# A change to a kernel

A Trainium2 kernel in raw Bass. Each change is traced through the code before it is run; then its result is given, and at the end why.

## The inputs

The reference program's inputs, by name, type and shape:

~~~text
L0_attn_x: float32 [4, 512, 256]
L0_attn_Wqkv: float32 [768, 256]
L0_attn_b_qkv: float32 [768]
L0_attn_Wout: float32 [256, 256]
L0_attn_b_out: float32 [256]
L0_ffn_lut: float32 [16]
L0_ffn_gate_idx: int32 [688, 256]
L0_ffn_up_idx: int32 [688, 256]
L0_ffn_down_idx: int32 [256, 688]
L1_attn_Wq: float32 [256, 256]
L1_attn_Wk: float32 [256, 64]
L1_attn_Wv: float32 [256, 64]
L1_attn_Wproj: float32 [256, 256]
L1_ffn_shared_w1: float32 [2, 256, 176]
L1_ffn_shared_b1: float32 [2, 176]
L1_ffn_shared_w2: float32 [2, 176, 256]
L1_ffn_shared_b2: float32 [2, 256]
L1_ffn_routed_w1: float32 [16, 256, 176]
L1_ffn_routed_b1: float32 [16, 176]
L1_ffn_routed_w2: float32 [16, 176, 256]
L1_ffn_routed_b2: float32 [16, 256]
L1_ffn_centroids: float32 [16, 256]
L1_ffn_bias: float32 [16]
~~~

## The kernel

This version passes the check below. Parts that the changes do not touch are left out, as marked.

~~~python
from contextlib import ExitStack
import numpy as np
import concourse.bass as bass
from concourse import mybir
F32 = mybir.dt.float32
F32R = mybir.dt.float32r
BF16 = mybir.dt.bfloat16
I32 = mybir.dt.int32
ACT = mybir.ActivationFunctionType
ALU = mybir.AluOpType
AX = mybir.AxisListType
P = 128
BATCHES = 4
SEQ = 512
D = 256
DH = D // P
TT = SEQ // P
TILES = BATCHES * TT
EPS = 1e-5
HEADS = 16
HD = D // HEADS
KV = 4
FF = 688
FT = -(-FF // P)
FW = [min(P, FF - P * m) for m in range(FT)]
LUT = 16
NS, NR, EF, TOPK = 2, 16, 176, 4
RT = NR * EF // P
ST = -(-NS * EF // P)
MT = RT + ST
MW = [P] * RT + [min(P, NS * EF - P * m) for m in range(ST)]
MORDER = list(range(RT, MT)) + list(range(RT))
# ... lines 33 to 39 stand in the diff
def hi_lo(x):
    u = np.asarray(x, np.float32)
    m, e = np.frexp(u.astype(np.float64))
    hi = np.ldexp(np.round(m * 4096) / 4096, e).astype(np.float32)
    return hi, (u - hi).astype(np.float32)
def constants():
    c = {}
    c["c_ident"] = np.eye(P, dtype=np.float32)
    q = np.arange(P)
# ... lines 49 to 54 left out
    place = np.zeros((P, 4, HEADS // 4, P), np.float32)
# ... lines 56 to 65 left out
    m = np.arange(1, HEADS + 1, dtype=np.float32) * np.float32(8.0 / HEADS)
    slopes = (np.float32(1.0) / np.float32(2.0) ** m).astype(np.float32)
    s_hi, s_lo = hi_lo(slopes * np.float32(4.0))
    qx = np.zeros((P, HEADS), np.float32)
# ... lines 70 to 82 left out
def kernel_program(nc, t, out):
    with ExitStack() as top:
        def sb(ctx, name, shape, dt=F32):
            return ctx.enter_context(nc.sbuf_tensor(name, shape, dt))
        def sem(name):
            return top.enter_context(nc.semaphore(name))
        PS = top.enter_context(nc.psum_tensor("PS", [P, 8, 512], F32))
        X = sb(top, "X", [P, TILES, D])
# ... lines 91 to 117 left out
        def ln_stats_dve(dve, b, g):
            for j in range(TT):
                dve.bn_stats(LST[:, j, :], X[:, bass.ds(b * TT + j, 1), :]).then_inc(ln_stats, 1)
            m_even, v_even, m_odd, v_odd = (LST[:, :, k] for k in (1, 2, 4, 5))
            dve.wait_ge(ln_stats, g * TT + TT)
            dve.tensor_tensor(LTMP[:, 0, :], m_even, m_odd, ALU.subtract).then_inc(ln_parts, 1)
# ... lines 124 to 136 left out
        def ln_norm_dve(dve, b, g, par):
            dve.wait_ge(ln_rstd, g + 1)
            for j in range(TT):
                dve.tensor_scalar(XN[:, par, j, :], X[:, bass.ds(b * TT + j, 1), :], LMEAN[:, j:j + 1],
                                  LRS[:, j:j + 1], ALU.subtract, ALU.mult).then_inc(xn_ready, 1)
        def ln_transpose_pe(pe, g, par, banks):
            pe.wait_ge(xn_ready, g * TT + TT)
            for f in range(DH):
                for j in range(TT):
                    mm = pe.transpose(PS[:, banks[f], j * P:(j + 1) * P],
                                      XN[:, par, j, f * P:(f + 1) * P], IDENT[:])
                mm.then_inc(xt_done, 1)
        def ln_hi_act(act, g, par, banks):
            for f in range(DH):
                act.wait_ge(xt_done, g * DH + f + 1)
                act.activation(XH[:, par, f, :], PS[:, banks[f], :], ACT.Copy).then_inc(xh_ready, 1)
        def ln_lo_dve(dve, g, par, banks):
            for f in range(DH):
                dve.wait_ge(xh_ready, g * DH + f + 1)
                dve.tensor_tensor(XL[:, par, f, :], PS[:, banks[f], :], XH[:, par, f, :].bitcast(F32),
                                  ALU.subtract).then_inc(xl_ready, 1)
        def three_passes(pe, psum, w_hi, w_lo, x_hi, x_lo, start, stop):
            pe.matmul(psum, w_hi, x_hi, start=start, stop=False)
            pe.matmul(psum, w_lo, x_hi, start=False, stop=False)
            return pe.matmul(psum, w_hi, x_lo, start=False, stop=stop)
# ... lines 162 to 164 left out
        ms = {n: sem("m_" + n) for n in (
            "raw0", "raw1", "raw2", "raw3", "w_hi", "w_lo", "const", "bs_sum", "sel", "zero", "ct_hi", "ct_lo",
            "b2_hi", "b2_lo", "logits", "scores", "gate_steps", "g2", "gt", "gt_ready",
            "hid", "gbc", "relu", "h", "hh", "hl", "h_used", "xn_added")}
        a0 = {n: sem("a0_" + n) for n in ATT_SEMS}
        a1 = {n: sem("a1_" + n) for n in ATT_SEMS}
        def start_sync(sp):
            for q in (a0["row"], a1["row"]):
                sp.sem_inc(q, ONE)
            sp.dma_start(IDENT[:], t["c_ident"]).then_inc(ident_in, 16)
        def start_pool(pool):
            for q in (fs["hl"], ms["hl"], a0["ctx_lo"], a1["ctx_lo"]):
                pool.sem_inc(q, ONE)
            pool.memset(MHALF[:], -0.5).then_inc(ready, 1)
            pool.wait_ge(ready, 1)
        def start_dve(dve):
            for q in (x_updated, fs["h"], ms["h"], a0["smax"], a0["x"], a1["smax"], a1["x"]):
                dve.sem_inc(q, ONE)
# ... lines 183 to 185 left out
        def start_pe(pe):
            for q in (y_done, fs["h_used"], ms["h_used"], a0["pv"], a1["pv"]):
                pe.sem_inc(q, ONE)
            pe.wait_ge(ident_in, 16)
        def start_act(act):
            for q in (y_copied, fs["silu"], ms["relu"], a0["exp"], a1["exp"], a0["pv_copied"], a1["pv_copied"]):
                act.sem_inc(q, ONE)
            for b in range(BATCHES):
                act.dma_start(X[:, b * TT:(b + 1) * TT, :],
                              t["L0_attn_x"][b].rearrange("(j p) d -> p j d", p=P)).then_inc(ins, 16)
        def ring(s, n, k, depth):
            return ONE + s * n + max(k - depth + 1, 0)
        def next_batch(i, u):
            return 2 * i + 1 if u == 0 else 2 - 2 * i
        def epilogue_copy_act(act, e, bias):
            act.wait_ge(y_done, ONE + e * DH + 1)
            if bias is None:
                act.activation(YS[:, 0, :], PS[:, 6, :], ACT.Copy).then_inc(y_copied, 1)
            else:
                act.activation(YS[:, 0, :], PS[:, 6, :], ACT.Identity, bias=bias[:, 0:1]).then_inc(y_copied, 1)
        def epilogue_copy_dve(dve, e, bias):
            dve.wait_ge(y_done, ONE + e * DH + 2)
# ... lines 208 to 211 left out
        def epilogue_transpose_pe(pe, e, g, follows=True):
            pe.wait_ge(y_copied, ONE + e * DH + DH)
# ... lines 214 to 221 left out
        def epilogue_add_dve(dve, e, b):
            for jj in range(2):
                dve.wait_ge(yt_done, e * 2 + jj + 1)
                xs = X[:, bass.ds(b * TT + 2 * jj, 2), :]
                dve.scalar_tensor_tensor(out=xs, in0=PS[:, jj, :].rearrange("p (j d) -> p j d", j=2), scalar=0.5,
                                         in1=xs, op0=ALU.mult, op1=ALU.add).then_inc(x_updated, 1)
        def ffn_weights(keep):
            WG = sb(keep, "WGU", [P, 2, 2, DH, FF], F32R)
            WD = sb(keep, "WD", [P, 2, FT, D], F32R)
            with ExitStack() as ctx:
# ... lines 232 to 246 left out
                with nc.Block() as block:
                    @block.sync
                    def _(sp):
                        sp.dma_start(LB[:], t["L0_ffn_lut"].partition_broadcast(P)).then_inc(fs["lut"], 16)
                        start_sync(sp)
                        full = (FT - 1) * P
                        for gu, (name, s_) in enumerate((("L0_ffn_gate_idx", "idx_gate"), ("L0_ffn_up_idx", "idx_up"))):
                            sp.dma_start(IX[:, gu, 0:FT - 1, :],
                                         t[name][0:full, :].rearrange("(o p) d -> p o d", p=P)).then_inc(fs[s_], 16)
                            sp.dma_start(IX[0:FF - full, gu, FT - 1, :], t[name][full:FF, :]).then_inc(fs[s_], 16)
                        sp.dma_start(IXD[:], t["L0_ffn_down_idx"].rearrange("(h p) f -> p h f", p=P)).then_inc(fs["idx_down"], 16)
# ... lines 258 to 280 left out
                    def _(dve):
                        start_dve(dve)
                        for n in range(len(units)):
                            make_masks(dve, n, range(POOL_FROM), fs["masks_dve"])
                            if n == 0:
                                for k in range(LUT):
                                    dve.wait_ge(fs["diag_hi"], k + 1)
                                    dve.scalar_tensor_tensor(out=DHL[:, k, 1, :], in0=IDENT[:], scalar=LB[:, k:k + 1],
                                                             in1=DHL[:, k, 0, :].bitcast(F32), op0=ALU.mult,
                                                             op1=ALU.subtract).then_inc(fs["diag_lo"], 1)
# ... lines 291 to 316 left out
                    def _(act):
# ... lines 318 to 320 left out
                        for k in range(LUT):
                            act.activation(DHL[:, k, 0, :], IDENT[:], ACT.Copy,
                                           scale=LB[:, k:k + 1]).then_inc(fs["diag_hi"], 1)
                        for n in range(len(units)):
                            for i, (cols, w, orows, dst) in enumerate(sums(n)):
                                q = 2 * n + i
                                act.wait_ge(fs["sums"], q + 1)
                                act.activation(dst, PS[0:orows, 2 + q % 4, 0:2 * w].rearrange("p (a n) -> p a n", a=2),
                                               ACT.Copy).then_inc(fs["sums_used"], 1)
# ... lines 330 to 332 left out
        def ffn_phase(phase, occ, WG, WD, e0):
            with ExitStack() as ctx:
# ... lines 335 to 345 left out
                def _(pe):
                    for i, u, b, s, e, g in steps(pe):
# ... lines 348 to 357 left out
                        def down(m):
                            w = FW[m]
                            pe.wait_ge(fs["hl"], ONE + s * FT + m + 1)
# ... lines 361 to 368 left out
                        pe.wait_ge(y_copied, ONE + e * DH)
# ... lines 370 to 373 left out
                        pe.wait_ge(x_updated, ONE + e * 2)
# ... lines 375 to 378 left out
                def _(act):
                    for i, u, b, s, e, g in steps(act):
# ... lines 381 to 385 left out
                        def hi(m):
                            act.wait_ge(fs["h"], ONE + s * FT + m + 1)
                            if m >= 2:
                                act.wait_ge(fs["h_used"], ONE + s * (FT - 1) + m - 1)
                            else:
                                act.wait_ge(y_done, ONE + e * DH)
                            act.activation(HH[0:FW[m], m % 2, :], HF[0:FW[m], m % 2, :], ACT.Copy).then_inc(fs["hh"], 1)
                        for m in range(FT):
                            if m >= 1:
                                hi(m - 1)
                            silu(m)
                        hi(FT - 1)
# ... lines 398 to 400 left out
                def _(dve):
                    for i, u, b, s, e, g in steps(dve):
                        nb = next_batch(i, u)
                        for m in range(FT):
                            w = FW[m]
                            dve.wait_ge(fs["silu"], ONE + s * FT + m + 1)
# ... lines 407 to 418 left out
                def _(pool):
                    for i, u, b, s, e, g in steps(pool):
                        for m in range(FT):
                            w = FW[m]
                            pool.wait_ge(fs["hh"], s * FT + m + 1)
                            pool.tensor_tensor(HL[0:w, m % 2, :], HF[0:w, m % 2, :], HH[0:w, m % 2, :].bitcast(F32),
                                               ALU.subtract).then_inc(fs["hl"], 1)
                            if m == 0:
                                ln_rstd_pool(pool, g + 1)
        def moe_phase(phase, occ, e0):
            with ExitStack() as ctx:
# ... lines 430 to 433 left out
                W = mb("W", [P, MT, 2, DH * P + D], F32R)
# ... lines 435 to 457 left out
                LAST = 4 * len(PHASES) - 1
                CONST = 5 * 16
                @block.sync
                def _(sp):
                    for k in range(MT):
                        if k >= RING:
                            sp.wait_ge(ms["w_lo"], occ * MT + k - RING + 1)
                        sp.dma_start(WRAW[:, k % RING, :], t["m_w"][k]).then_inc(ms[f"raw{k % RING}"], 16)
# ... lines 466 to 469 left out
                def _(act):
                    for dst, name in ((CR, "m_centroids"), (B1, "m_b1"), (B2R, "m_b2"), (BS2, "m_bs2")):
                        act.dma_start(dst[:], t[name]).then_inc(ms["const"], 16)
                    act.dma_start(RB[:], t["L1_ffn_bias"].partition_broadcast(P)).then_inc(ms["const"], 16)
# ... lines 474 to 477 left out
                    def gates_in(r):
                        act.wait_ge(ms["gt"], r + 1)
                        act.activation(GT[:, r % 2, :], PS[:, 1, :], ACT.Copy).then_inc(ms["gt_ready"], 1)
                    def split_hi(k):
                        m = MORDER[k]
                        act.wait_ge(ms[f"raw{k % RING}"], raw_loads(k))
                        act.activation(W[:, m, 0, :], WRAW[:, k % RING, :], ACT.Copy).then_inc(ms["w_hi"], 1)
                    for b, par, s, e, g in STEPS:
# ... lines 486 to 496 left out
                        def hi(k):
                            m, w = MORDER[k], MW[MORDER[k]]
                            if m >= RT:
                                act.wait_ge(ms["relu"], ONE + s * MT + k + 1)
                            else:
                                act.wait_ge(ms["h"], ONE + s * RT + k - ST + 1)
                            if k >= 2:
                                act.wait_ge(ms["h_used"], ring(s, MT - 1, k, 2))
                            else:
                                act.wait_ge(y_done, ONE + e * DH)
                            act.activation(HH[0:w, k % 2, :], HF[0:w, k % 2, :], ACT.Copy).then_inc(ms["hh"], 1)
                        if b == 0:
                            split_hi(0)
                            act.wait_ge(ms["const"], occ * CONST + CONST)
                            act.activation(CT[:, 0, :, :], CR[:], ACT.Copy).then_inc(ms["ct_hi"], 1)
                            split_hi(1)
                            act.activation(B2[:, 0, :], B2R[:], ACT.Copy).then_inc(ms["b2_hi"], 1)
                        for k in range(MT):
# ... lines 515 to 519 left out
                            if k >= 1:
                                hi(k - 1)
                            if k == ST and b == 0:
                                gates_in(s)
                            if k == 13 and g < LAST:
                                ln_hi_act(act, g + 1, 1 - par, (0, 1))
# ... lines 526 to 529 left out
                        hi(MT - 1)
                        epilogue_copy_act(act, e, BS)
                @block.gpsimd
                def _(pool):
                    pool.wait_ge(ms["zero"], 3 * occ + 3)
                    pool.dma_start(SEL[0:2 * NR, :, :].rearrange("p m c -> p (m c)"), t["c_sel"]).then_inc(ms["sel"], 16)
                    for b, par, s, e, g in STEPS:
                        def split_lo(k):
                            m = MORDER[k]
                            pool.wait_ge(ms["w_hi"], occ * MT + k + 1)
                            pool.tensor_tensor(W[:, m, 1, :], WRAW[:, k % RING, :], W[:, m, 0, :].bitcast(F32),
                                               ALU.subtract).then_inc(ms["w_lo"], 1)
# ... lines 542 to 544 left out
                        for k in range(MT):
# ... lines 546 to 549 left out
                            pool.tensor_tensor(HL[0:w, k % 2, :], HF[0:w, k % 2, :], HH[0:w, k % 2, :].bitcast(F32),
                                               ALU.subtract).then_inc(ms["hl"], 1)
# ... lines 552 to 554 left out
                def _(dve):
                    for dst, v in ((SEL[:].bitcast(F32), 0.0), (SC[:, :, NR:], PAD), (G2[:].bitcast(F32), 0.0)):
                        dve.memset(dst, v).then_inc(ms["zero"], 1)
                    dve.wait_ge(ms["ct_hi"], occ + 1)
                    dve.tensor_tensor(CT[:, 1, :, :], CR[:], CT[:, 0, :, :].bitcast(F32), ALU.subtract).then_inc(ms["ct_lo"], 1)
                    dve.wait_ge(ms["const"], CONST * (occ + 1))
                    dve.tensor_tensor(BS[:], BS2[:, 0, :], BS2[:, 1, :], ALU.add).then_inc(ms["bs_sum"], 1)
                    dve.wait_ge(ms["b2_hi"], occ + 1)
                    dve.tensor_tensor(B2[:, 1, :], B2R[:], B2[:, 0, :].bitcast(F32), ALU.subtract).then_inc(ms["b2_lo"], 1)
                    dve.wait_ge(ms["zero"], 3 * occ + 3)
# ... lines 565 to 580 left out
                    def gate_values(r):
# ... lines 582 to 589 left out
                        link(dve.tensor_reduce(GS[:, 0, :], GK[:], AX.X, ALU.add))
# ... lines 591 to 596 left out
                        dve.tensor_tensor(G2[:, :, NR:2 * NR], GK[:], G2[:, :, 0:NR].bitcast(F32),
                                          ALU.subtract).then_inc(ms["g2"], 1)
                    for b, par, s, e, g in STEPS:
# ... lines 600 to 605 left out
                        for r in range(RT):
                            k = ST + r
                            dve.wait_ge(ms["relu"], ONE + s * MT + k + 1)
# ... lines 609 to 612 left out
                            if g < LAST:
                                if r == 2:
                                    ln_stats_dve(dve, (b + 1) % BATCHES, g + 1)
                                if r == 4:
                                    ln_norm_dve(dve, (b + 1) % BATCHES, g + 1, 1 - par)
                                if r == 11:
                                    ln_lo_dve(dve, g + 1, 1 - par, (0, 1))
                            if r == 7:
                                xs = X[:, b * TT:(b + 1) * TT, :]
                                dve.scalar_tensor_tensor(out=xs, in0=XN[:, par, :, :], scalar=0.5, in1=xs,
# ... lines 623 to 632 left out
                def _(pe):
                    for b, par, s, e, g in STEPS:
# ... lines 635 to 639 left out
                        def router(r, par):
                            for j in range(TT):
                                tok = slice(j * P, (j + 1) * P)
                                for f in range(DH):
                                    dst = PS[:, 0, j * NR:(j + 1) * NR]
                                    for n, (x_, c_) in enumerate(((XH, 0), (XL, 0), (XH, 1))):
                                        mm = pe.matmul(dst, x_[:, par, f, tok], CT[:, c_, f, :],
# ... lines 647 to 653 left out
                        def up(k):
                            m, w = MORDER[k], MW[MORDER[k]]
                            if b == 0:
                                pe.wait_ge(ms["w_lo"], occ * MT + k + 1)
                            pe.wait_ge(ms["relu"], ring(s, MT, k, 2))
                            for f in range(DH):
                                cols = slice(f * P, f * P + w)
                                mm = three_passes(pe, PS[0:w, 2 + k % 2, :], W[:, m, 0, cols], W[:, m, 1, cols],
                                                  XH[:, par, f, :], XL[:, par, f, :], f == 0, f == DH - 1)
                            mm.then_inc(ms["hid"], 1)
                        def down(k):
                            m, w = MORDER[k], MW[MORDER[k]]
                            pe.wait_ge(ms["hl"], ONE + s * MT + k + 1)
                            for f in range(DH):
                                cols = slice(DH * P + f * P, DH * P + (f + 1) * P)
                                mm = three_passes(pe, PS[:, 6 + f, :], W[0:w, m, 0, cols], W[0:w, m, 1, cols],
# ... lines 670 to 675 left out
                        for k in range(MT):
                            up(k)
                            if k == 0 and b == 0:
                                pe.wait_ge(ms["ct_lo"], occ + 1)
                                pe.wait_ge(x_updated, ONE + e * 2)
                                router(s, par)
# ... lines 682 to 692 left out
                            if k == 12 and g < LAST:
                                pe.wait_ge(x_updated, ONE + e * 2)
                                ln_transpose_pe(pe, g + 1, 1 - par, (0, 1))
                            if k == 15 and b < BATCHES - 1:
                                pe.wait_ge(xl_ready, (g + 1) * DH + DH)
                                router(s + 1, 1 - par)
                            if k == 20 and b < BATCHES - 1:
                                gates_transposed(s + 1)
                            if k == LAG:
                                pe.wait_ge(y_copied, ONE + e * DH)
# ... lines 703 to 712 left out
        def attn_phase(phase, first_layer):
            A = a0 if first_layer else a1
            TILE_ORDER = (0, 2, 1, 3) if first_layer else (0, 2, 1)
            NI = len(TILE_ORDER)
            NK = 8 if first_layer else 2
            NV = 2 if first_layer else 1
            VH = HEADS if first_layer else KV
            COLS = 3 * D if first_layer else 2 * D + 3 * KV * HD
            QUADS = HEADS // 4
            O0 = DH * COLS
            K0 = 2 * D
            V0 = 2 * D if first_layer else K0 + 2 * KV * HD
            with ExitStack() as ctx:
                def ab(name, shape, dt=F32):
                    return sb(ctx, f"{name}_{phase}", shape, dt)
                W = ab("W", [P, 2, O0 + QUADS * D], F32R)
# ... lines 729 to 734 left out
                QZ = ab("QZ", [P, HEADS, SEQ], F32R)
# ... lines 736 to 739 left out
                NM = ab("NM", [P, TT, HEADS])
                MROW = ab("MROW", [4, 2, SEQ], F32R)
                TRI = [sum(SEQ - P * x for x in range(kt)) for kt in range(TT + 1)]
                PT = ab("PT", [P, 2, 2, TRI[TT]])
                WR = PT[:].rearrange("p a b n -> p (a b n)")[:, 0:O0 + QUADS * D]
# ... lines 745 to 747 left out
                if first_layer:
                    QX = ab("QX", [P, HEADS])
# ... lines 750 to 753 left out
                    COS = ab("COS", [P, SEQ])
                    SIN = ab("SIN", [P, SEQ])
                    RA = ab("RA", [P, 2, SEQ])
                    RB_ = ab("RB", [P, 2, SEQ])
                    RC = ab("RC", [P, 3, SEQ])
                block = ctx.enter_context(nc.Block())
                def steps(eng):
                    with eng.Fori(0, BATCHES // 2) as i:
# ... lines 762 to 768 stand in the diff
                    if k // 2 + 1 < HEADS // 2:
                        core.append(("PLACE", k // 2 + 1))
                    for kk in (k, k + 1):
                        if kk == k + 1 and 0 <= x < 2 * HEADS:
                            core.append(("ST", x))
                        if kk < 4 * HEADS:
                            core.append(("S", kk))
                        if kk >= 17 and (kk - 17) % 16 == 0 and (kk - 17) // 16 < QUADS:
# ... lines 777 to 779 left out
                    if 0 <= x - 2 < 2 * HEADS:
                        core.append(("PV", x - 2))
                    for name, at in (("COPY", 9), ("SUMS", 10), ("SPREAD", 11), ("HI", 12)):
                        if x >= at and (x - at) % 8 == 0 and (x - at) // 8 < QUADS:
                            core.append((name, (x - at) // 8))
                    core += [("OUT", q) for q, at in enumerate((34, 36, 37, 38)) if x == at]
                for name, n in (("PLACE", 8), ("S", 64), ("NMT", 4), ("ST", 32), ("PV", 32), ("COPY", 4),
                                ("SUMS", 4), ("SPREAD", 4), ("HI", 4), ("OUT", 4), ("LN_T", 1)):
                    assert [x for x in core if x[0] == name] == [(name, y) for y in range(n)], name
                def bank7_read(a, event):
                    done = [x for x in core[:core.index(event)] if x[0] in ("NMT", "SUMS", "SPREAD")]
                    if not done:
# ... lines 792 to 802 stand in the diff
                                   (BOB[:], t["a0_bo"].partition_broadcast(P)), (QX[:], t["c_qx"])]
                    else:
# ... lines 805 to 818 stand in the diff
                    pool.dma_start(PLACE[:].rearrange("p a b c -> p (a b c)"), t["c_place"]).then_inc(A["cast"], 16)
                    pool.dma_start(IDB[:], t["c_ident"]).then_inc(A["cast"], 16)
                    pool.dma_start(MKB[:], t["c_mask"]).then_inc(A["cast"], 16)
                    pool.dma_start(MTB[:], t["c_maskT"]).then_inc(A["cast"], 16)
                    if first_layer:
                        pool.wait_ge(A["const"], N_CONST)
                    for i, u, b, a, g in steps(pool):
                        if first_layer:
                            pool.wait_ge(xn_ready, g * TT + TT)
                            xs = X[:, bass.ds(b * TT, TT), :]
                            pool.tensor_tensor(xs, xs, BOB[:].unsqueeze(1).broadcast_to([P, TT, D]),
                                               ALU.add).then_inc(A["bias"], 1)
                        else:
                            for n, tile in enumerate(TILE_ORDER):
                                w = P if tile < 2 else KV * HD
                                pool.wait_ge(A["rope"], 6 * a + 2 * n + 2)
                                pool.tensor_tensor(RC[0:w, tile, :], RA[0:w, n % 2, :], RB_[0:w, n % 2, :],
                                                   ALU.add).then_inc(A["sum"], 1)
                                pool.wait_ge(A["hi"], NI * a + n + 1)
                                pool.tensor_tensor(QKL[0:w, tile, :], RC[0:w, tile, :], QKH[0:w, tile, :].bitcast(F32),
                                                   ALU.subtract).then_inc(A["lo"], 1)
                        for kind, k in core:
                            if kind == "LN_STATS":
                                ln_rstd_pool(pool, g + 1)
                            if kind == "HI":
                                pool.wait_ge(A["ctx_hi"], 4 * a + k + 1)
                                pool.tensor_tensor(QKL[:, k, :], YS[:, k % 2, :], QKH[:, k, :].bitcast(F32),
                                                   ALU.subtract).then_inc(A["ctx_lo"], 1)
# ... lines 847 to 854 stand in the diff
                                act.wait_ge(A["proj"], NI * a + n + 1)
                                act.activation(QKH[:, tile, :], PS[:, n, :], ACT.Identity,
                                               bias=BQK[:, tile:tile + 1]).then_inc(A["hi"], 1)
                            else:
                                w = P if tile < 2 else KV * HD
                                act.wait_ge(A["sum"], NI * a + n + 1)
                                act.activation(QKH[0:w, tile, :], RC[0:w, tile, :], ACT.Copy).then_inc(A["hi"], 1)
                        for kind, k in core:
                            if kind == "PLACE":
                                act.wait_ge(A["place_q"], 8 * a + k + 1)
                                for half in range(2):
                                    rows = slice(64 * half, 64 * half + 64)
                                    z = 2 * k + half
                                    if first_layer:
                                        act.activation(QZ[rows, z, :], PS[rows, 6 + k % 2, :], ACT.Identity,
                                                       bias=QX[rows, z:z + 1]).then_inc(A["qz"], 1)
                                    else:
                                        act.activation(QZ[rows, z, :], PS[rows, 6 + k % 2, :],
# ... lines 873 to 879 stand in the diff
                                n = SEQ - P * kt
                                if kt == 0:
                                    act.wait_ge(A["pv"], ring(a, 8, p, 2))
                                for zi in range(2):
                                    v = 2 * k + zi
                                    act.wait_ge(A["st"], 64 * a + v + 1)
                                    act.activation(PT[:, p % 2, zi, TRI[kt]:TRI[kt] + n], PS[:, 3 + v % 3, 0:n],
                                                   ACT.Exp, scale=0.25).then_inc(A["exp"], 1)
                            if kind == "COPY":
                                act.wait_ge(A["pv"], ONE + 8 * a + 2 * k + 2)
                                act.wait_ge(A["ctx_lo"], ring(a, 4, k, 2))
                                act.activation(YS[:, k % 2, :], PS[:, 6, :], ACT.Copy).then_inc(A["pv_copied"], 1)
                            if kind == "HI":
                                act.wait_ge(A["ctx"], 4 * a + k + 1)
                                act.activation(QKH[:, k, :], YS[:, k % 2, :], ACT.Copy).then_inc(A["ctx_hi"], 1)
                            if kind == "LN_T":
# ... lines 896 to 905 stand in the diff
                        for n, tile in enumerate(TILE_ORDER):
                            if first_layer:
                                dve.wait_ge(A["hi"], NI * a + n + 1)
                                dve.scalar_tensor_tensor(out=QKL[:, tile, :], in0=PS[:, n, :],
                                                         scalar=BQK[:, tile:tile + 1],
                                                         in1=QKH[:, tile, :].bitcast(F32), op0=ALU.add,
                                                         op1=ALU.subtract).then_inc(A["lo"], 1)
                            else:
                                w = P if tile < 2 else KV * HD
                                dve.wait_ge(A["proj"], NI * a + n + 1)
                                if n == 2:
                                    dve.wait_ge(A["sum"], NI * a + 1)
                                dve.tensor_tensor(RA[0:w, n % 2, :], PS[0:w, 2 * n, :], COS[0:w, :],
                                                  ALU.mult).then_inc(A["rope"], 1)
                                dve.tensor_tensor(RB_[0:w, n % 2, :], PS[0:w, 2 * n + 1, :], SIN[0:w, :],
                                                  ALU.mult).then_inc(A["rope"], 1)
                        for jj in range(NV):
                            dve.wait_ge(A["v"], NV * a + jj + 1)
                            if first_layer:
                                dve.tensor_tensor(V[:, 2 * jj:2 * jj + 2, :, 0:HD],
                                                  PS[:, 4 + jj, :].rearrange("p (j h d) -> p j h d", j=2, h=HEADS),
                                                  BVB[:].rearrange("p (h d) -> p h d", d=HD).unsqueeze(1).broadcast_to([P, 2, HEADS, HD]),
                                                  ALU.add).then_inc(A["v_ready"], 1)
                            else:
                                dve.tensor_copy(V[:, :, :, 0:HD],
                                                PS[:, 6, 0:TT * KV * HD].rearrange("p (j h d) -> p j h d", j=TT, h=KV)).then_inc(A["v_ready"], 1)
                        for kind, k in core:
                            if kind == "PLACE" and k < NK:
                                dve.wait_ge(A["place_k"], NK * a + k + 1)
                                dve.tensor_tensor(KS[:, k, :], PS[:, 4 + k % 2, :], KX[:], ALU.add).then_inc(A["kz"], 1)
# ... lines 936 to 942 stand in the diff
                            if kind == "LN_NORM":
                                ln_norm_dve(dve, nb, g + 1, 1 - u)
                            if kind == "LN_T":
                                ln_lo_dve(dve, g + 1, 1 - u, (0, 1))
                            if kind == "SUMS":
                                dve.wait_ge(A["sums"], 4 * a + k + 1)
                                if k:
                                    dve.wait_ge(A["spread"], 4 * a + k)
# ... lines 951 to 955 left out
                                dve.tensor_tensor(YS[:, k % 2, :], YS[:, k % 2, :], PS[:, 7, :],
                                                  ALU.mult).then_inc(A["ctx"], 1)
                        if first_layer:
                            dve.wait_ge(A["bias"], a + 1)
                        for jj in range(2):
                            dve.wait_ge(A["o"], 2 * a + jj + 1)
                            xs = X[:, bass.ds(b * TT + 2 * jj, 2), :]
                            dve.tensor_tensor(xs, PS[:, 2 + 2 * jj:4 + 2 * jj, 0:D], xs, ALU.add).then_inc(A["x"], 1)
# ... lines 964 to 972 stand in the diff
                            return W[:, part, f * COLS + c0:f * COLS + c0 + n]
                        def project(dst, c0, n):
                            for f in range(DH):
                                mm = three_passes(pe, dst, w_cols(0, f, c0, n), w_cols(1, f, c0, n), xh[:, f, :],
                                                  xl[:, f, :], f == 0, f == DH - 1)
                            return mm
                        pe.wait_ge(xl_ready, g * DH + DH)
                        pe.wait_ge(A["x"], ONE + 2 * a)
                        for n, tile in enumerate(TILE_ORDER):
                            if first_layer:
                                project(PS[:, n, :], tile * P, P).then_inc(A["proj"], 1)
                            else:
# ... lines 985 to 987 left out
                                mm.then_inc(A["proj"], 1)
                        pe.wait_ge(A["pv_copied"], ONE + 4 * a)
                        w = VH * HD
                        for j in range(TT):
                            tok = slice(j * P, (j + 1) * P)
                            dst = PS[:, 4 + j // 2, (j % 2) * w:(j % 2 + 1) * w] if first_layer else PS[:, 6, j * w:(j + 1) * w]
                            for f in range(DH):
                                mm = three_passes(pe, dst, xh[:, f, tok], xl[:, f, tok], w_cols(0, f, V0, w),
                                                  w_cols(1, f, V0, w), f == 0, f == DH - 1)
                            if not first_layer and j == TT - 1 or first_layer and j % 2:
                                mm.then_inc(A["v"], 1)
                        for kind, k in core:
                            if kind == "PLACE":
                                tl, cc = divmod(k, 4)
                                if cc == 0:
# ... lines 1003 to 1008 stand in the diff
                                pe.matmul(PS[:, 6 + k % 2, :], PLACE[:, 1, cc, :], QKL[:, tl, :], start=False,
                                          stop=True).then_inc(A["place_q"], 1)
                                if k < NK:
                                    if k >= 2:
                                        pe.wait_ge(A["kz"], NK * a + k - 1)
                                    r, src = (P, 2 + tl) if first_layer else (KV * HD, 2)
                                    pe.matmul(PS[:, 4 + k % 2, :], PLACE[0:r, 2, cc, :], QKH[0:r, src, :], start=True, stop=False)
                                    pe.matmul(PS[:, 4 + k % 2, :], PLACE[0:r, 3, cc, :], QKL[0:r, src, :], start=False,
                                              stop=True).then_inc(A["place_k"], 1)
                            if kind == "S":
                                z, qt = divmod(k, TT)
                                if qt == 0:
                                    pe.wait_ge(A["qz"], 16 * a + z + 1)
                                    pe.wait_ge(A["kz"], NK * a + kidx(z) + 1)
                                if k == 2:
                                    pe.wait_ge(A["lo"], NI * a + NI)
                                tok = slice(qt * P, (qt + 1) * P)
                                if k >= 3:
                                    pe.wait_ge(A["smax"], ring(a, 64, k, 3))
                                pe.matmul(PS[:, k % 3, 0:P * (qt + 1)], QZ[:, z, tok],
                                          KS[:, kidx(z), 0:P * (qt + 1)], start=True, stop=False)
                                pe.matmul(PS[:, k % 3, tok], IDB[:], MKB[:], start=False, stop=True).then_inc(A["s"], 1)
                            if kind == "NMT":
                                pe.wait_ge(A["smax"], ONE + 64 * a + 16 * (k + 1))
                                pe.wait_ge(*bank7_read(a, (kind, k)))
                                for qt in range(TT):
                                    mm = pe.transpose(PS[0:4, 7, qt * P:(qt + 1) * P], NM[:, qt, 4 * k:4 * k + 4], IDENT[:])
                                mm.then_inc(A["mt"], 1)
                            if kind == "ST":
                                n, kt = divmod(k, TT)
# ... lines 1039 to 1045 stand in the diff
                                        pe.wait_ge(A["exp"], ring(a, 64, v, 3))
                                    pe.matmul(PS[:, 3 + v % 3, 0:SEQ - P * kt], KS[:, kidx(z), kt * P:(kt + 1) * P],
                                              QZ[:, z, kt * P:SEQ], start=True, stop=False)
                                for v in (2 * k, 2 * k + 1):
                                    pe.matmul(PS[:, 3 + v % 3, 0:P], IDB[:], MTB[:], start=False,
                                              stop=True).then_inc(A["st"], 1)
                            if kind == "PV":
                                n, kt = divmod(k, TT)
                                pe.wait_ge(A["exp"], ONE + 64 * a + 2 * k + 2)
                                if k % 8 == 0:
                                    pe.wait_ge(A["pv_copied"], ONE + 4 * a + k // 8)
                                for zi in range(2):
                                    z = 2 * n + zi
                                    vh = z if first_layer else (z // 8) * 2 + z % 2
                                    rows = slice(32 * (z % 4), 32 * (z % 4) + 32)
                                    mm = pe.matmul(PS[rows, 6, kt * P:SEQ], V[:, kt, vh, :],
                                                   PT[:, n % 2, zi, TRI[kt]:TRI[kt + 1]], start=kt == 0,
# ... lines 1063 to 1065 left out
                            if kind == "SUMS":
                                pe.wait_ge(A["pv_copied"], ONE + 4 * a + k + 1)
# ... lines 1068 to 1080 left out
                            if kind == "LN_T":
                                pe.wait_ge(A["smax"], ONE + 64 * a + 64)
                                ln_transpose_pe(pe, g + 1, 1 - u, (0, 1))
                            if kind == "OUT":
                                if k == 0:
                                    pe.wait_ge(A["exp"], ONE + 64 * a + 64)
                                pe.wait_ge(A["ctx_lo"], ONE + 4 * a + k + 1)
                                cols = slice(O0 + k * D, O0 + (k + 1) * D)
                                for j in range(TT):
                                    tok = slice(j * P, (j + 1) * P)
                                    mm = three_passes(pe, PS[:, 2 + j, 0:D], QKH[:, k, tok], QKL[:, k, tok],
                                                      W[:, 0, cols], W[:, 1, cols], k == 0, k == QUADS - 1)
                                    if k == QUADS - 1 and j % 2:
                                        mm.then_inc(A["o"], 1)
        def run(kinds, first_phase, WG=None, WD=None):
            for phase, kind in enumerate(kinds, first_phase):
                seen = PHASES[:phase].count(kind)
                e0 = BATCHES * sum(x in ("ffn", "moe") for x in PHASES[:phase])
                if kind == "ffn":
                    ffn_phase(phase, seen, WG, WD, e0)
                elif kind == "moe":
                    moe_phase(phase, seen, e0)
                else:
                    attn_phase(phase, kind == "attn0")
        lut_phases = max([n + 1 for n, x in enumerate(PHASES) if x == "ffn"], default=0)
# ... lines 1106 to 1126 left out
        with ExitStack() as keep:
            if lut_phases:
                WG, WD = ffn_weights(keep)
                run(PHASES[:lut_phases], 0, WG, WD)
        run(PHASES[lut_phases:], lut_phases)
        with nc.Block() as block:
            @block.sync
            def _(sp):
                for b in range(BATCHES):
                    sp.dma_start(out[b].rearrange("(j p) d -> p j d", p=P),
                                 X[:, b * TT:(b + 1) * TT, :]).then_inc(stored, 16)
                sp.wait_ge(stored, 16 * BATCHES)
# ... lines 1139 to 1143 left out
def layouts(x):
# ... lines 1145 to 1165 left out
    def out_rows(w_out, head):
        rows = np.zeros((4, 4, 2 * HD, D), np.float32)
        for z in range(HEADS):
# ... lines 1169 to 1172 left out
    a["a0_w"] = np.concatenate([qkv_columns(x["L0_attn_Wqkv"].T), out_rows(x["L0_attn_Wout"].T, lambda z: z)], 1)
# ... lines 1174 to 1179 left out
    a["a1_w"] = np.concatenate([qkv_columns(w), out_rows(x["L1_attn_Wproj"],
# ... lines 1181 to 1197 left out
~~~

## The check

Each version is built for the chip and then run in the instruction-level simulator with its race detector on. The run must end, and the outputs must be finite and agree with the reference within bounds. A version can fail by a data race, a semaphore race, a deadlock, NaN or inf, wrong values, a read of memory that it has not written, or a refusal by the build. The simulator fills memory that was never written with NaN and refuses most reads of bytes that still belong to an earlier tile.

## Change 1, to the kernel above

~~~diff
--- before.py
+++ after.py
@@ -33,7 +33,7 @@
 PAD = -1.0e30
 ONE = 1
 PHASES = ["ffn", "attn0", "ffn", "moe", "attn1", "moe"]
-ATT_SEMS = ("load", "w_hi", "w_lo", "const", "cast", "zero", "proj", "rope", "sum", "hi", "lo", "v", "v_ready",
+ATT_SEMS = ("load", "load_out", "w_hi", "w_lo", "const", "cast", "zero", "proj", "rope", "sum", "hi", "lo", "v", "v_ready",
             "place_q", "qz", "place_k", "kz", "s", "smax", "mt", "mrow", "row", "st", "exp", "pv", "pv_copied",
             "sums", "recip", "recip_wide", "spread",
             "ctx", "ctx_hi", "ctx_lo", "o", "x", "bias")
@@ -762,7 +762,7 @@
                         for u in range(2):
                             b = 2 * i + u
                             yield i, u, b, b, 4 * phase + b
-                LEAD = 24
+                LEAD = 28
                 core = [("PLACE", 0)]
                 for k in range(0, 2 * (4 * QUADS * 2 + 8) + LEAD, 2):
                     x = (k - LEAD) // 2
@@ -792,11 +792,14 @@
                         return A["qz"], 16 * a + 16
                     kind, k = done[-1]
                     return A[{"NMT": "mrow", "SUMS": "recip", "SPREAD": "ctx"}[kind]], 4 * a + k + 1
+                def nm_column(z):
+                    return 4 * (z // 4) + 2 * (z % 2) + z % 4 // 2
                 def kidx(z):
                     return z // 2 if first_layer else z // 8
                 @block.sync
                 def _(sp):
-                    sp.dma_start(WR, t["a0_w" if first_layer else "a1_w"]).then_inc(A["load"], 16)
+                    w_in = t["a0_w" if first_layer else "a1_w"]
+                    sp.dma_start(WR[:, 0:O0], w_in[:, 0:O0]).then_inc(A["load"], 16)
                     consts = [(PICK[:], t["c_pick"]), (KX[:], t["c_kx"])]
                     if first_layer:
                         consts += [(BQK[:], t["a0_bqk"]), (BVB[:], t["a0_bv"].partition_broadcast(P)),
@@ -805,14 +808,14 @@
                         consts += [(COS[:], t["c_cos"]), (SIN[:], t["c_sin"])]
                     for dst, src in consts:
                         sp.dma_start(dst, src).then_inc(A["const"], 16)
+                    sp.dma_start(WR[:, O0:], w_in[:, O0:]).then_inc(A["load_out"], 16)
                     for i, u, b, a, g in steps(sp):
                         for y in range(QUADS):
                             sp.wait_ge(A["mrow"], 4 * a + y + 1)
-                            for zi in range(4):
-                                z = 4 * y + zi
-                                row = 64 * (z % 2) + 50
-                                sp.dma_start(QZ[row:row + 1, z, :].bitcast(F32),
-                                             MROW[zi:zi + 1, y % 2, :].bitcast(F32)).then_inc(A["row"], 16)
+                            for par in range(2):
+                                row = 64 * par + 50
+                                sp.dma_start(QZ[row:row + 1, 4 * y + par:4 * y + par + 3:2, :].bitcast(F32),
+                                             MROW[2 * par:2 * par + 2, y % 2, :].bitcast(F32)).then_inc(A["row"], 16)
                 N_CONST = 16 * (6 if first_layer else 4)
                 @block.gpsimd
                 def _(pool):
@@ -847,8 +850,11 @@
                 @block.scalar
                 def _(act):
                     act.wait_ge(A["load"], 16)
-                    act.activation(W[:, 0, :], WR, ACT.Copy).then_inc(A["w_hi"], 1)
+                    act.activation(W[:, 0, 0:O0], WR[:, 0:O0], ACT.Copy).then_inc(A["w_hi"], 1)
+                    act.wait_ge(A["load_out"], 16)
+                    act.activation(W[:, 0, O0:], WR[:, O0:], ACT.Copy).then_inc(A["w_hi"], 1)
                     act.wait_ge(A["const"], N_CONST)
+                    act.wait_ge(A["zero"], 2)
                     for i, u, b, a, g in steps(act):
                         for n, tile in enumerate(TILE_ORDER):
                             if first_layer:
@@ -873,7 +879,7 @@
                                                        ACT.Copy).then_inc(A["qz"], 1)
                             if kind == "NMT":
                                 act.wait_ge(A["mt"], 4 * a + k + 1)
-                                act.wait_ge(A["row"], ONE + 256 * a + 64 * max(k - 1, 0))
+                                act.wait_ge(A["row"], ONE + 128 * a + 32 * max(k - 1, 0))
                                 act.activation(MROW[:, k % 2, :], PS[0:4, 7, :], ACT.Copy).then_inc(A["mrow"], 1)
                             if kind == "ST":
                                 p, kt = divmod(k, TT)
@@ -896,10 +902,15 @@
                                 ln_hi_act(act, g + 1, 1 - u, (0, 1))
                 @block.vector
                 def _(dve):
-                    dve.memset(QZ[:].bitcast(F32), 0.0).then_inc(A["zero"], 1)
+                    dve.memset(QZ[:, 0:HEADS // 2, :].bitcast(F32), 0.0).then_inc(A["zero"], 1)
+                    dve.wait_ge(A["w_hi"], 1)
+                    dve.tensor_tensor(W[:, 1, 0:O0], WR[:, 0:O0], W[:, 0, 0:O0].bitcast(F32),
+                                      ALU.subtract).then_inc(A["w_lo"], 1)
+                    dve.memset(QZ[:, HEADS // 2:, :].bitcast(F32), 0.0).then_inc(A["zero"], 1)
                     dve.memset(V[:, :, :, HD:], 1.0).then_inc(A["zero"], 1)
-                    dve.wait_ge(A["w_hi"], 1)
-                    dve.tensor_tensor(W[:, 1, :], WR, W[:, 0, :].bitcast(F32), ALU.subtract).then_inc(A["w_lo"], 1)
+                    dve.wait_ge(A["w_hi"], 2)
+                    dve.tensor_tensor(W[:, 1, O0:], WR[:, O0:], W[:, 0, O0:].bitcast(F32),
+                                      ALU.subtract).then_inc(A["w_lo"], 1)
                     dve.wait_ge(A["const"], N_CONST)
                     for i, u, b, a, g in steps(dve):
                         nb = next_batch(i, u)
@@ -936,7 +947,7 @@
                             if kind == "S":
                                 z, qt = divmod(k, TT)
                                 dve.wait_ge(A["s"], 64 * a + k + 1)
-                                dve.tensor_reduce(NM[:, qt, z:z + 1], PS[:, k % 3, 0:P * (qt + 1)], AX.X, ALU.max,
+                                dve.tensor_reduce(NM[:, qt, nm_column(z):nm_column(z) + 1], PS[:, k % 3, 0:P * (qt + 1)], AX.X, ALU.max,
                                                   negate=True).then_inc(A["smax"], 1)
                             if kind == "LN_STATS":
                                 ln_stats_dve(dve, nb, g + 1)
@@ -964,9 +975,6 @@
                 @block.tensor
                 def _(pe):
                     pe.wait_ge(A["w_lo"], 1)
-                    pe.wait_ge(A["cast"], 64)
-                    pe.wait_ge(A["zero"], 2)
-                    pe.wait_ge(A["const"], N_CONST)
                     for i, u, b, a, g in steps(pe):
                         xh, xl = XH[:, u, :, :], XL[:, u, :, :]
                         def w_cols(part, f, c0, n):
@@ -1003,6 +1011,10 @@
                                     pe.wait_ge(A["lo"], NI * a + (2 if tl == 0 else NI))
                                 if k == 0:
                                     pe.wait_ge(A["v_ready"], NV * a + NV)
+                                    pe.wait_ge(A["cast"], 64)
+                                    pe.wait_ge(A["zero"], 3)
+                                    pe.wait_ge(A["const"], N_CONST)
+                                    pe.wait_ge(A["w_lo"], 2)
                                 if k >= 2:
                                     pe.wait_ge(A["qz"], 16 * a + 2 * (k - 1))
                                 pe.matmul(PS[:, 6 + k % 2, :], PLACE[:, 0, cc, :], QKH[:, tl, :], start=True, stop=False)
@@ -1039,7 +1051,7 @@
                                 if k == 0:
                                     pe.wait_ge(A["kz"], NK * a + NK)
                                 if k % 8 == 0:
-                                    pe.wait_ge(A["row"], ONE + 256 * a + 64 * (k // 8 + 1))
+                                    pe.wait_ge(A["row"], ONE + 128 * a + 32 * (k // 8 + 1))
                                 for zi in range(2):
                                     z, v = 2 * n + zi, 2 * k + zi
                                     if v >= 3:
~~~

### Trace

**Step 1. The hunks in order.**
- `ATT_SEMS` gains `load_out`, one semaphore in each of `a0` and `a1`.
- `LEAD` goes from 24 to 28, which moves ST, PV, COPY, SUMS, SPREAD, HI and OUT later against S and NMT in `core`. Banks 3 to 7 are concerned.
- `nm_column` is added; `WR` is loaded in two DMAs split at `O0`.
- Row DMAs: two per quad instead of four, each MROW [2 rows] to QZ [1 row, 2 heads]; `row` rises 32 per quad, 128 per batch.
- ACT: `W` hi is split in two, with waits on `load_out` and `zero` 2.
- ACT's NMT wait on `row` is rescaled.
- DVE: the QZ memset is in halves, `W` lo in halves; `zero` totals 3, `w_lo` 2.
- DVE's max goes to the permuted NM column.
- PE: the `cast`, `zero` and `const` waits move to PLACE 0, with `w_lo` 2.
- PE's ST wait on `row` is rescaled.

**Step 2. Weight split.** Does any reader meet half-loaded bytes? ACT waits `load` 16, copies `WR[:, 0:O0]`, then waits `load_out` 16 and copies the tail. The two loads have separate semaphores, so one load's partial completions cannot fill the other's count. DVE waits `w_hi` 1 for the first part and 2 for the second, so its tail read follows the tail DMA through ACT. PE starts on `w_lo` 1 and reads `f * COLS + c0 + n`, at most `DH * COLS` = `O0`: 1536 in attn0, 1408 in attn1. V ends at 512 + 128 + 64 = 704 = `COLS` in attn1. The tail is read only in OUT, after `w_lo` 2. `WR` aliases `PT`: the first Exp into PT waits `st`, which PE signals after `pe.wait_ge(A["w_lo"], 2)`, so both DVE reads of WR have ended.

**Step 3. Start-up waits.** Is there a cycle? DVE clears half of QZ, waits `w_hi` 1 (ACT needs only the DMA), subtracts, then clears the second half and sets V's ones. ACT waits `zero` 2 after its two copies, neither of which needs DVE. DVE's `w_hi` 2 needs only ACT. The chain ends.

Does `zero` 2 mean both QZ halves? The increments come from one engine in the order half, half, V, and the Trainium skill's PSUM page gives the VectorE queue as strict FIFO with updates fired on completion. The third comes after the second, so 2 covers all of QZ before ACT's `QZ[rows, z, :]` write.

**Step 4. Moved PE waits.** What does PE touch before PLACE 0? The projection reads W, XH, XL and writes PS. Lines 985 to 987 are not shown, but the shown `project` reads no constant. PLACE (`cast` 64 = four DMAs of 16), IDB, MKB, V's ones (`zero` 3) and PICK are first used from PLACE 0 on, after the waits. ACT waits `const` before BQK, DVE before COS and BVB. The first-layer Pool waits `const` for BOB. Repeating the waits in later batches is harmless, since the counts only stay or rise.

**Step 5. Permutation.** `nm_column(z)` gives 0, 2, 1, 3 for z = 0, 1, 2, 3. The transpose of `NM[:, qt, 4k:4k+4]` puts column c on MROW row c. For par 0, rows 0 and 1 hold z = 4y and 4y+2; the destination `4*y+par : 4*y+par+3 : 2` is heads 4y and 4y+2 on partition 50. For par 1, rows 2 and 3 hold 4y+1 and 4y+3, sent to partition 114. At y = 3, par 1 the slice 13:16:2 is 13, 15, inside 16 heads. Old rows were `64 * (z % 2) + 50`, and these agree.

**Step 6. Legality of the row DMA.** The destination is [1, 2, 512] and the source [2, 512]: 1024 elements each, in the same order. Partitions come from dim 0 on both sides (one, and two), and the step of two heads stays within a partition row, as the SBUF page demands. The ranks differ, though; whether the builder wants equal shapes rather than equal counts is not shown, and the Trainium skill does not say. This stays an open risk, not a finding.

**Step 7. `row` counts.** Two DMAs of 16 per quad give 32, and 128 per batch. ACT before MROW slot k%2: at k = 2 it waits ONE+128a+32, quad 0 done; at k = 3, 64, quad 1 done; at k = 0 or 1, ONE+128a, all of the previous batch. ST at k = 0, 8, 16, 24 waits for 32, 64, 96, 128.

The DMA page warns that DMAs in flight on one semaphore can fill each other's counts. Can quad y+1 start before quad y ends? With LEAD 28, ST(8y) stands at k = 28 + 16y, and NMT(y+1) at kk = 33 + 16y, so k = 32 + 16y. PE waits for all of quad y's `row` in ST(8y) before it issues the transposes that lead to `mrow` y+2 and so to the next DMAs. For y = 0 that is 28 against 32; for y = 2, 60 against 64. So only one quad's pair is in flight, and every wait asks for its full total. The margin is smaller than with 24, but holds.

**Step 8. QZ rows.** Does the DMA collide with a reader? Quad y's DMA follows `mrow`, hence `smax` 16(y+1), hence all S reads of its four heads and their `qz` writes. ST reads them after `row`. The next batch's `qz` writes follow `place_q`, queued on PE after every ST. NM is rewritten only after S of the next batch, behind NMT(3) on PE.

**Step 9. Shifted `core`.** SUMS(q) is at k = 48 + 16q, SPREAD(q) at 50 + 16q, NMT at 16, 32, 48, 64. At k = 48 NMT(2) comes first, then SUMS(0). `bank7_read` scans the list up to the event, so SUMS(0) would get `mrow` 4a+3 and NMT(3) at 64 gets `ctx` 4a+1. PE's own SUMS and SPREAD lines are left out in part; NMT's call is shown. ACT can serve `mrow` 3: its `row` wait needs only quad 0. NMT never falls between a SUMS and its SPREAD.

The loop ends at k = 106, x = 39, so HI(3) at x = 36 and OUT(3) at 38 exist, and the shown order asserts hold. PE, ACT, DVE and Pool walk one list, with each producer earlier than its consumer, and SP follows `mrow` quad by quad, so no cycle appears. The LN placement, lines 777 to 779, is not shown.

Banks: place_k ends with PLACE 7 (k = 12), before ST(0) at 28, which also waits all `kz`. OUT(0) waits `exp` 64, which follows every `smax`, so bank 2 is free.

**Step 10. Weighing.** No fault is found. The riskiest new access is the paired row DMA into QZ with its halved counts; ST's `pe.wait_ge(A["row"], ONE + 128 * a + 32 * (k // 8 + 1))`, standing before the next NMT, closes it. What is left is the rank difference in that DMA and the unseen lines. The forecast is that this version passes.

Verdict before the run: it passes the check (chance of passing: 80 in 100).

### Result

The version passed the check.

## Why change 1 passed

A near version failed with a semaphore race:

~~~text
SemaphoreRace: PE (I-2307) waits for semaphore $218 a1_row >= 33, which can be met by SP (I-169) (incremented it to 17), SP (I-170) (incremented it to 33) and also by SP (I-174) (incremented it to 49), SP (I-175) (incremented it to 65): on hardware the wait may pass after either.
~~~

From that version to this one (the hunks that bear on the fault; 7 others are left out):

~~~diff
--- before.py
+++ after.py
@@ -763,5 +763,5 @@
                             b = 2 * i + u
                             yield i, u, b, b, 4 * phase + b
-                LEAD = 36
+                LEAD = 28
                 core = [("PLACE", 0)]
                 for k in range(0, 2 * (4 * QUADS * 2 + 8) + LEAD, 2):
~~~

The place most easily broken is the shared count `row`. Each quad now sends two DMAs of 16 on it, so PE's `pe.wait_ge(A["row"], ONE + 128 * a + 32 * (k // 8 + 1))` is sound only while every later quad's DMA is ordered after that wait or after the increments that it counts. The DMA page of the Trainium skill gives the rule: each DMA posts its 16 in parts, so a second DMA on the same semaphore can fill the first one's count.

`LEAD = 28` keeps it right. ST(8y) stands at k = 28 + 16y and NMT(y+1) at k = 32 + 16y. PE therefore sees all of quad y land before it issues the transposes that lead, through `mt` and `mrow`, to quad y+1's DMAs.

The near version has `LEAD = 36`, which puts ST(0) at k = 36, behind NMT(1) at 32. Quad 1's DMAs can then start while PE still waits for quad 0. The message says so: `a1_row >= 33` is meant for the increments to 17 and 33, but those to 49 and 65 can meet it too. The message counts two `row` increments of 16 per quad there, as here; the 7 hunks left out are not printed. The message alone shows the race; wrong data from it on a chip is not run.

The trace in hindsight. The forecast was right. Step 7 decided it: 28 against 32 for y = 0 and 60 against 64 for y = 2, recounted and correct, with the margin of 4 that `LEAD = 36` turns negative. A false step: step 1, "Banks 3 to 7 are concerned"; the moved OUT writes `PS[:, 2 + j, 0:D]`, banks 2 to 5, so the range is 2 to 7. Step 9 does treat bank 2. The pass settles the doubt of step 6: the builder takes a [1, 2, 512] destination against a [2, 512] source, and the values agree. Steps 4 and 9 rested partly on left-out lines, the rope projection and the PE side of SUMS and SPREAD.

To carry over. When a schedule offset such as `LEAD` moves in a kernel whose DMAs share one counting semaphore, recompute whether the wait for one group's full total still stands before the instruction that releases the next group's DMAs, or whether those DMAs are otherwise ordered after the increments that the wait counts.
